# A change to a kernel

A Trainium2 kernel in raw Bass. Each change is traced through the code before it is run; then its result is given, and at the end why.

## The inputs

From the reference program:

~~~python
kernel_name = 'mk_early_fusion_embed_d1_tok_img512_r4_d51876'
~~~

The reference program's inputs, by name, type and shape:

~~~text
x: float32 [64, 96, 96, 3]
x_txt: int32 [64, 32]
L0_tok_conv_w: float32 [16, 16, 15, 128]
L0_tok_conv_b: float32 [128]
L0_tok_gamma: float32 [128]
L0_tok_beta: float32 [128]
L0_tok_dense_w: float32 [128, 128]
L0_tok_dense_b: float32 [128]
L0_txt_bin_embeddings: float32 [51, 128]
L0_txt_w1: float32 [1, 128]
L0_txt_b1: float32 [128]
L0_txt_w2: float32 [128, 128]
L0_txt_b2: float32 [128]
L0_attn_expand: float32 [128, 544]
L0_attn_project: float32 [256, 128]
L0_attn_position_bias_mult: float32 []
L0_ffn_gamma: float32 [128]
L0_ffn_beta: float32 [128]
L0_ffn_Wd: float32 [64, 128, 128]
L0_ffn_spline_bases: float32 [64, 128, 16]
L0_ffn_spline_slopes: float32 [64, 128, 16]
L0_ffn_Wu: float32 [64, 128, 128]
L0_ffn_scale: float32 [64]
~~~

## The kernel

This version passes the check below. Parts that the changes do not touch are left out, as marked.

~~~python
from contextlib import ExitStack
import numpy as np
import concourse.bass as bass
from concourse import mybir
F32 = mybir.dt.float32
BF16 = mybir.dt.bfloat16
I32 = mybir.dt.int32
ALU = mybir.AluOpType
ACT = mybir.ActivationFunctionType
AX = mybir.AxisListType
P = 128
D = 128
B = 64
IMG = 96
PATCH = 16
CH = 3
GRID_W = IMG // PATCH
S_IMG = GRID_W * GRID_W
S_TXT = 32
S = S_IMG + S_TXT
N = B * S
GB = 4
NG = B // GB
GI = GB * S_IMG
HI = GI // 2
GT = GB * S_TXT
GS = GB * S
WIN = PATCH + 2
KCH = 8
KP = (WIN * WIN - 4) * CH // KCH
BINS = 51
NB = BINS - 1
QK = 16
KOFF = 32
E = 64
CL = 8
TPC = E // CL
GRID = 16
T = N // P
TT = 2 * P
NT2 = N // TT
ST = 32
NTILE = -(-(E + (N - E) // ST) // 8) * 8
TI = 8
SI = TI * ST
NI = NTILE // TI
NI_SURE = -(-(N // ST) // TI)
SLOTS = NTILE * ST
LEVELS = GRID.bit_length() - 1
WROW = 2 * D + 2 * GRID
SIG_C = E // NG
EPS_TOK = 1e-3
EPS = 1e-5
HUGE = 3.0e38
RING = 4
WR = 4
ROW = 2 * D + 1
SCL = 2 * D
SC = SLOTS // P
def fixed(g):
    return isinstance(g, int)
def pipelined(eng, n, stages, unroll=2, sure=None, ordered=False):
    if not ordered:
        stages = sorted(stages, key=lambda at: -at[0])
    depth = max(lag for lag, _ in stages)
    head = -(-(depth + unroll) // unroll) * unroll
    rest = ((sure or n) - head) // unroll * unroll + head
    def peeled(i):
        for lag, stage in stages:
            if 0 <= i - lag < n:
                stage(i - lag, (i - lag) % unroll)
    for i in range(head):
        peeled(i)
    with eng.Fori(head // unroll, rest // unroll) as turn:
        for u in range(unroll):
            for lag, stage in stages:
                stage(turn * unroll + (u - lag), (u - lag) % unroll)
    for i in range(rest, n + depth):
        peeled(i)
def free_again(eng, sem, g, slots):
    if not fixed(g) or g >= slots:
        eng.wait_ge(sem, g - slots + 1)
def where_used(eng, tiles, stage):
    def run(g, par):
        if not fixed(g) or g < NI_SURE:
            stage(g, par)
        else:
            with eng.If(tiles > g * TI):
                stage(g, par)
    return run
def spread_to(ap, dim, count):
    ap = ap.unsqueeze(dim)
    return ap.broadcast_to([count if i == dim else n for i, n in enumerate(ap.shape)])
def build(nc, t, out):
    with ExitStack() as ctx:
        def sb(name, shape, dt=F32):
            return ctx.enter_context(nc.sbuf_tensor(name, shape, dt))
        def sem(name):
            return ctx.enter_context(nc.semaphore(name))
        bank = [ctx.enter_context(nc.psum_tensor(f"bank{i}", [P, 512], F32)) for i in range(8)]
        token_rows = nc.dram_tensor("token_rows", (N, ROW), F32).ap()
# ... lines 102 to 104 left out
        before = sb("before", [P, P], BF16)
# ... lines 106 to 118 left out
        bins = sb("bins", [BINS, D])
        x_col = sb("x_col", [GT, NG], I32)
        is0 = sb("is0", [GT, NG])
        not0 = sb("not0", [GT, NG])
        dense = sb("dense", [P, D])
        dense_bias = sb("dense_bias", [P, 1])
# ... lines 125 to 140 left out
        place_of = nxT[:, E * T:2 * E * T]
        big = sb("big", [P, RING * KCH * GI + 5 * KCH * D])
        patches = big[0:KP, 0:RING * KCH * GI].rearrange("p (r k n) -> p r k n", r=RING, k=KCH)
        w5 = big[0:KP, RING * KCH * GI:].rearrange("p (s k) -> p s k", s=5)
        LOOK = 2 * GRID // 2 * SI
        look = big[:, 0:2 * LOOK].rearrange("p (r a k n) -> p r a k n", r=2, a=2, k=GRID // 2)
# ... lines 147 to 194 left out
        s_ld = {k: sem(f"ld_{k}") for k in ("const", "text", "image", "attn", "route")}
        s_patch = [sem(f"patch{i}") for i in range(RING)]
        names = """conv_used fold_done fold_step setup_step mask_ready
            hid_ready enc_mm enc_ready sim_mm top_ready exp_ready prob_step prob_ready pt_mm pt_ready
            emb_mm emb_ready txt_cols
            conv_mm conv_ready ctr_mm ctr_ready var_mm root_ready recip_ready spread_mm norm_ready
            dense_mm img_ready bias_mm bias_ready
            ctr1_mm ctr1_ready var1_mm root1_ready recip1_ready spread1_mm x1_ready nx1_ready hx_ready
            pre_mm gate_ready
# ... lines 204 to 216 left out
        COLS = dict(w1=0, b1=1, b2=2, conv_b=3, tok_gamma=4, tok_beta=5, dense_b=6, ffn_gamma=7, ffn_beta=8)
        def col(name):
            return cols[:, COLS[name]:COLS[name] + 1]
        def cols_of(g, width):
            return bass.ds(g * width, width)
# ... lines 222 to 224 left out
        def _(sp):
# ... lines 226 to 234 left out
            def load_sig(c):
                if c >= WR:
                    sp.wait_ge(s["sig_red"], c - WR + 1)
                sp.dma_start(sig_buf[:, c % WR],
                             t["packs"][c * SIG_C:(c + 1) * SIG_C, :, 0:D].rearrange("e p h -> p e h")
                             ).then_inc(s_sig[c % WR], 16)
            for c in range(WR):
                load_sig(c)
            for g in range(NG):
                if g == RING:
                    for c in range(WR, NG):
                        load_sig(c)
                if g >= RING:
                    sp.wait_ge(s["conv_mm"], g - RING + 1)
                sp.dma_start(patches[:, g % RING], t["patches"][g]).then_inc(s_patch[g % RING], 16)
            for g in range(NT2):
                sp.wait_ge(s["res_out"], g + 1)
                sp.wait_ge(s["scale_ready"], g + 1)
                sp.dma_start(token_rows[g * TT:(g + 1) * TT, :].rearrange("(i p) c -> p i c", p=P),
                             rows[:, 2 * g:2 * g + 2, :]).then_inc(s["rows_stored"], 16)
            sp.wait_ge(s["owner_ready"], 1)
            sp.wait_ge(s["sig_red"], NG)
            def load_packs(g, par):
                free_again(sp, s["y_mm"], g, WR)
                for j in range(TI):
                    e = sp.value_load(owner[0:1, bass.ds(g * TI + j, 1)], min_val=0, max_val=E - 1)
                    sp.dma_start(wts[:, par, j, :], t["packs"][bass.ds(e, 1)].rearrange("e p w -> (e p) w")
                                 ).then_inc(s_wts[par], 16)
            sp.wait_ge(s["used_ready"], 1)
            tiles = sp.value_load(used[0:1, 0:1], min_val=NI_SURE * TI - TI + 1, max_val=NTILE)
            pipelined(sp, NI, [(0, where_used(sp, tiles, load_packs))], unroll=WR, sure=NI_SURE)
            def stored(g, par):
                sp.wait_ge(s_stored[par], 32 * (g // WR + 1))
            for g in range(NI_SURE - WR, NI):
                where_used(sp, tiles, stored)(g, g % WR)
        @block.gpsimd
        def _(pool):
            for name, dst in (("before", before), ("upto", upto), ("ones_bf", ones_bf), ("tie", tie),
                              ("tile_no", tile_no), ("count_up", count_up),
                              ("p_plus1", p_plus1)):
                pool.dma_start(dst[:, :], t[name]).then_inc(s_ld["route"], 16)
            pool.dma_start(scale_row[:, :], t["scale"].partition_broadcast(P)).then_inc(s_ld["route"], 16)
            pool.wait_ge(s_ld["image"], 32)
            for k in range(1, 5):
                if k > 1:
                    pool.wait_ge(s["fold_step"], k - 1)
                pool.tensor_tensor(w5[:, 0, :], w5[:, 0, :], w5[:, k, :], ALU.add
                                   ).then_inc(s["fold_step"] if k < 4 else s["fold_done"], 1)
            def add_norm(g, par):
                pool.wait_ge(s["x1_ready"], g + 1)
                here = hT[:, cols_of(g, TT)]
                pool.tensor_tensor(here, here, s_d[:, par, 0:TT], ALU.add).then_inc(s["hx_ready"], 1)
            pipelined(pool, NT2, [(5, add_norm)])
            def add_res(g, par):
                pool.wait_ge(s["x2_ready"], g + 1)
                free_again(pool, s["turn_mm"], g, 2)
                pool.tensor_tensor(s_e[:, par, 0:TT], h2T[:, cols_of(g, TT)], s_d[:, par, 0:TT],
                                   ALU.add).then_inc(s["res_ready"], 1)
            pipelined(pool, NT2, [(5, add_res)])
            pool.wait_ge(s["rows_stored"], 16 * NT2)
            pool.wait_ge(s["fetch_ready"], 1)
            def fetch(g, par):
                if not fixed(g) or g >= WR:
                    pool.wait_ge(s_stored[par], (g - par) * (32 // WR))
                    pool.sem_inc(s["slot_waited"], 1)
                for k, src in enumerate((fetch_at, store_at)):
                    pool.tensor_copy(at_now[:, par, 2 * k:2 * k + 2], src[:, bass.ds(g * 2, 2)]
                                     ).then_inc(s["index_ready"], 1)
                pool.wait_ge(s["index_ready"], 2 * g + 2)
                pool.sem_inc(s["slot_waited"], 1)
                for a in range(2):
                    pool.indirect_dma_start(
                        rows_in[:, par, a, :], None, token_rows[:, :],
                        bass.IndirectOffsetOnAxis(ap=at_now[:, par, a:a + 1], axis=0)).then_inc(s_rows[par], 16)
            def position(g, par):
                pool.wait_ge(s["prep_step"], 2 * g + 2)
                free_again(pool, s["inside_ready"], g, 2)
                here = frac[:, par % 2]
                pool.tensor_tensor(here, cell_at[:, par % 2], c128[:, 1:2].broadcast_to([P, SI]), ALU.subtract
                                   ).then_inc(s["start_ready"], 1)
                pool.wait_ge(s["start_ready"], g + 1)
                pool.tensor_tensor(here, s_b[:, par % 2, 0:SI], here, ALU.subtract).then_inc(s["frac_ready"], 1)
            def inside_cell(g, par):
                pool.wait_ge(s["look_step"], LEVELS * g + LEVELS)
                pool.wait_ge(s["frac_ready"], g + 1)
                free_again(pool, s["spline_ready"], g, 2)
                pool.tensor_tensor(inside[:, par % 2], frac[:, par % 2], look[:, par % 2, 1, 0], ALU.mult
                                   ).then_inc(s["inside_ready"], 1)
            def store(g, par):
                pool.wait_ge(s["y_ready"], 2 * g + 2)
                here = rows_out[:, par % 2]
                pool.tensor_tensor(here, here, rows_in[:, par, :, D:2 * D], ALU.add).then_inc(s["row_ready"], 1)
                pool.wait_ge(s["row_ready"], g + 1)
                pool.sem_inc(s["row_waited"], 1)
                for a in range(2):
                    pool.indirect_dma_start(
                        out[:, :], bass.IndirectOffsetOnAxis(ap=at_now[:, par, 2 + a:3 + a], axis=0),
                        here[:, a, :], None, bounds_check=N - 1, oob_is_err=False).then_inc(s_stored[par], 16)
            pool.wait_ge(s["used_ready"], 1)
            tiles = pool.value_load(used[0:1, 0:1], min_val=NI_SURE * TI - TI + 1, max_val=NTILE)
            pipelined(pool, NI, [(lag, where_used(pool, tiles, stage)) for lag, stage in
                                 ((2, position), (4, store), (3, inside_cell), (0, fetch))],
                      unroll=WR, sure=NI_SURE, ordered=True)
        @block.scalar
        def _(act):
            for name, dst in (("rel", rel), ("causal", causal), ("veil", veil), ("expand", expand)):
                act.dma_start(dst[:, :], t[name]).then_inc(s_ld["attn"], 16)
            act.dma_start(project[:, :, :], t["project"]).then_inc(s_ld["attn"], 16)
            act.dma_start(pbm[:, :], t["pbm"].partition_broadcast(P)).then_inc(s_ld["attn"], 16)
            act.wait_ge(s_ld["text"], 16 * 6)
            def hidden(g, par):
                free_again(act, s["enc_mm"], g, 2)
                act.activation(s_a[:, par, 0:GT], x_txt[:, cols_of(g, GT)], ACT.Relu, bias=col("b1"),
                               scale=col("w1")).then_inc(s["hid_ready"], 1)
            def encoded(g, par):
                act.wait_ge(s["enc_mm"], g + 1)
                free_again(act, s["sim_mm"], g, 2)
                act.activation(s_b[:, par, 0:GT], bank[6 * par][:, 0:GT], ACT.Identity, bias=col("b2")
                               ).then_inc(s["enc_ready"], 1)
            def exps(g, par):
                act.wait_ge(s["top_ready"], g + 1)
                free_again(act, s["prob_ready"], g, 2)
                act.activation(s_c[:, par, 0:NB], bank[4 + par][:, 0:NB], ACT.Exp, bias=small[:, par, 0:1],
                               accum_out=small[:, par, 1:2]).then_inc(s["exp_ready"], 1)
            def embedded(g, par):
                act.wait_ge(s["emb_mm"], g + 1)
                act.activation(hT[:, cols_of(g, GS)].rearrange("p (b s) -> p b s", s=S)[:, :, S_IMG:S],
                               bank[3][:, 0:GT].rearrange("p (b s) -> p b s", s=S_TXT), ACT.Copy
                               ).then_inc(s["emb_ready"], 1)
            pipelined(act, NG, [(0, hidden), (2, encoded), (4, exps), (6, embedded)])
            def conv_out(g, par):
                act.wait_ge(s["conv_mm"], g + 1)
                free_again(act, s["ctr_mm"], g, 2)
                act.activation(s_a[:, par, 0:GI], bank[0][:, 0:GI], ACT.Identity, bias=col("conv_b")
                               ).then_inc(s["conv_ready"], 1)
            def centred(g, par):
                act.wait_ge(s["ctr_mm"], g + 1)
                free_again(act, s["norm_ready"], g, 2)
                act.activation(s_b[:, par, 0:GI], bank[1][:, 0:GI], ACT.Copy).then_inc(s["ctr_ready"], 1)
                act.activation(s_c[:, par, 0:GI], bank[1][:, 0:GI], ACT.Square).then_inc(s["ctr_ready"], 1)
            def root(g, par):
                act.wait_ge(s["var_mm"], g + 1)
                free_again(act, s["recip_ready"], g, 2)
                act.activation(roots[0:HI, par, 0:2], bank[2][0:HI, 0:2], ACT.Sqrt, bias=eps[0:HI, 0:1]
                               ).then_inc(s["root_ready"], 1)
            def image_out(g, par):
                act.wait_ge(s["dense_mm"], g + 1)
                act.activation(hT[:, cols_of(g, GS)].rearrange("p (b s) -> p b s", s=S)[:, :, 0:S_IMG],
                               bank[4][:, 0:GI].rearrange("p (b s) -> p b s", s=S_IMG), ACT.Identity,
                               bias=dense_bias[:, 0:1]).then_inc(s["img_ready"], 1)
            act.wait_ge(s_ld["attn"], 16 * 6)
            act.activation(mask[:, :], rel[:, :], ACT.Sigmoid, bias=pbm[0:S, :]).then_inc(s["mask_ready"], 1)
            act.wait_ge(s["bias_ready"], 1)
            act.wait_ge(s_ld["const"], 16 * 4)
            pipelined(act, NG, [(0, conv_out), (1, centred), (2, root), (4, image_out)])
            def centred1(g, par):
                act.wait_ge(s["ctr1_mm"], g + 1)
                act.activation(ctr1[:, cols_of(g, TT)], bank[0][:, 0:TT], ACT.Copy).then_inc(s["ctr1_ready"], 1)
                free_again(act, s["var1_mm"], g, 2)
                act.activation(s_c[:, par, 0:TT], bank[0][:, 0:TT], ACT.Square).then_inc(s["ctr1_ready"], 1)
            def root1(g, par):
                act.wait_ge(s["var1_mm"], g + 1)
                free_again(act, s["recip1_ready"], g, 2)
                v = bank[1][:, 0:2]
                act.activation(roots[:, par, 0:2], v, ACT.Sqrt, bias=eps[:, 1:2]).then_inc(s["root1_ready"], 1)
                act.activation(roots[:, par, 2:4], v, ACT.Sqrt, bias=eps[:, 2:3], scale=1.0 + EPS
                               ).then_inc(s["root1_ready"], 1)
            pipelined(act, NT2, [(1, centred1), (3, root1)])
            def gates(g, par):
                act.wait_ge(s["pre_mm"], g + 1)
                act.activation(gate_loc[:, cols_of(g, GS)], bank[4 + par][:, 0:GS], ACT.Gelu
                               ).then_inc(s["gate_ready"], 1)
                act.activation(gate_v[:, cols_of(g, GS)], bank[6 + par][:, 0:GS], ACT.Gelu
                               ).then_inc(s["gate_ready"], 1)
            pipelined(act, NG, [(0, gates)])
            def q_out(g, par):
                act.wait_ge(s["qk_mm"], g + 1)
                free_again(act, s["s_mm"], g, 2)
                act.activation(s_a[0:QK, par], bank[0][0:QK, 0:GS], ACT.Copy).then_inc(s["q_ready"], 1)
            def v_out(g, par):
                act.wait_ge(s["vt_mm"], g + 1)
                free_again(act, s["av_mm"], g, 2)
                act.activation(s_v[0:S, par], bank[3][0:S, :], ACT.Copy).then_inc(s["v_ready"], 1)
            def soft_exp(g, par):
                act.wait_ge(s["shifted_ready"], g + 1)
                act.activation(s_d[0:S, par], s_d[0:S, par], ACT.Exp).then_inc(s["expd_ready"], 1)
            def p_out(g, par):
                act.wait_ge(s["pp_mm"], g + 1)
                free_again(act, s["av_mm"], g, 2)
                act.activation(s_c[0:S, par], bank[5][0:S, 0:GS], ACT.Copy).then_inc(s["pp_ready"], 1)
            def attended(g, par):
                act.wait_ge(s["av_mm"], g + 1)
                free_again(act, s["out_mm"], g, 2)
                act.activation(s_e[:, par], bank[6][:, 0:GS], ACT.Copy).then_inc(s["at_ready"], 1)
            pipelined(act, NG, [(5, attended), (3, v_out), (4, p_out), (2, soft_exp), (0, q_out)], ordered=True)
            def centred2(g, par):
                act.wait_ge(s["ctr2_mm"], g + 1)
                act.activation(ctr2[:, cols_of(g, TT)], bank[0][:, 0:TT], ACT.Copy).then_inc(s["ctr2_ready"], 1)
                free_again(act, s["var2_mm"], g, 2)
                act.activation(s_c[:, par, 0:TT], bank[0][:, 0:TT], ACT.Square).then_inc(s["ctr2_ready"], 1)
            def root2(g, par):
                act.wait_ge(s["var2_mm"], g + 1)
                free_again(act, s["recip2_ready"], g, 2)
                v = bank[1][:, 0:2]
                act.activation(roots[:, par, 0:2], v, ACT.Sqrt, bias=eps[:, 1:2]).then_inc(s["root2_ready"], 1)
                act.activation(roots[:, par, 2:4], v, ACT.Sqrt, bias=eps[:, 2:3], scale=1.0 + EPS
                               ).then_inc(s["root2_ready"], 1)
            def affine(g, par):
                act.wait_ge(s["x2_ready"], g + 1)
                free_again(act, s["turn_mm"], g, 2)
                act.activation(s_c2[:, par], s_xn[:, par], ACT.Identity, bias=col("ffn_beta"),
                               scale=col("ffn_gamma")).then_inc(s["xf_ready"], 1)
                act.wait_ge(s["xf_ready"], g + 1)
                act.activation(signs[:, par], s_c2[:, par], ACT.Sign).then_inc(s["sign_ready"], 1)
            def turned(g, par):
                act.wait_ge(s["turn_mm"], g + 1)
                pair = rows[:, bass.ds(g * 2, 2), :]
                act.activation(pair[:, :, 0:D], bank[4][:, 0:TT].rearrange("p (i d) -> p i d", d=D), ACT.Copy
                               ).then_inc(s["xf_out"], 1)
                act.activation(pair[:, :, D:2 * D], bank[5][:, 0:TT].rearrange("p (i d) -> p i d", d=D), ACT.Copy
                               ).then_inc(s["res_out"], 1)
            s_xn = s_v[:, :, 0:TT]
            s_c2 = s_a[:, :, 0:TT]
            pipelined(act, NT2, [(1, centred2), (3, root2), (5, affine), (7, turned)])
            def x_out(g, par):
                act.wait_ge(s["turn3_mm"], g + 1)
                free_again(act, s["h3_mm"], g, 2)
                act.activation(s_a[:, par % 2, 0:SI], bank[0][:, 0:SI], ACT.Copy).then_inc(s["x3_ready"], 1)
            def cell(g, par):
                act.wait_ge(s["h3_mm"], g + 1)
                free_again(act, s["frac_ready"], g, 2)
                act.activation(s_b[:, par % 2, 0:SI], bank[1][:, 0:SI], ACT.Sigmoid).then_inc(s["cell_ready"], 1)
            def fill(g, par):
                free_again(act, s["spline_ready"], g, 2)
                for a in range(2):
                    tab = wts[:, par, :, 2 * D + a * GRID:2 * D + (a + 1) * GRID:2]
                    act.activation(look[:, par % 2, a].rearrange("p k (j n) -> p k j n", n=ST),
                                   spread_to(tab.rearrange("p j k -> p k j"), 3, ST),
                                   ACT.Copy).then_inc(s["fill_ready"], 1)
            def y_out(g, par):
                act.wait_ge(s["y_mm"], g + 1)
                if not fixed(g) or g >= 2:
                    before_last = (par - 2) % WR
                    act.wait_ge(s_stored[before_last], (g - 2 - before_last) * (32 // WR) + 32)
                for a in range(2):
                    act.activation(rows_out[:, par % 2, a], bank[2][:, a * D:(a + 1) * D], ACT.Copy,
                                   scale=rows_in[:, par, a, SCL:SCL + 1]).then_inc(s["y_ready"], 1)
            act.wait_ge(s["used_ready"], 1)
            tiles = act.value_load(used[0:1, 0:1], min_val=NI_SURE * TI - TI + 1, max_val=NTILE)
            pipelined(act, NI, [(lag, where_used(act, tiles, stage)) for lag, stage in
                                ((0, x_out), (0, cell), (0, fill), (2, y_out))],
                      unroll=WR, sure=NI_SURE, ordered=True)
        @block.tensor
        def _(pe):
            def mm(o, l, r, start=True, stop=True):
                return pe.matmul(o, l, r, start=start, stop=stop)
            pe.wait_ge(s_ld["text"], 16 * 6)
            pe.wait_ge(s_ld["const"], 16 * 4)
            def encode(g, par):
                pe.wait_ge(s["hid_ready"], g + 1)
                free_again(pe, s["enc_ready"], g, 2)
                mm(bank[6 * par][:, 0:GT], w2[:, :], s_a[:, par, 0:GT]).then_inc(s["enc_mm"], 1)
            def similar(g, par):
                pe.wait_ge(s["enc_ready"], g + 1)
                free_again(pe, s["exp_ready"], g, 2)
                mm(bank[4 + par][:, 0:NB], s_b[:, par, 0:GT], bins_t[:, :]).then_inc(s["sim_mm"], 1)
            def turn_p(g, par):
                pe.wait_ge(s["prob_ready"], g + 1)
                free_again(pe, s["pt_ready"], g, 1)
                pe.transpose(bank[2][:, 0:GT], s_d[:, par, 0:P], ident[:, :]).then_inc(s["pt_mm"], 1)
            def embed(g, par):
                pe.wait_ge(s["pt_ready"], g + 1)
                free_again(pe, s["emb_ready"], g, 1)
                mm(bank[3][:, 0:GT], bins[:, :], s_e[0:BINS, par, 0:GT]).then_inc(s["emb_mm"], 1)
            pipelined(pe, NG, [(1, encode), (3, similar), (5, turn_p), (6, embed)])
            pe.wait_ge(s_ld["image"], 32)
            pe.wait_ge(s["emb_ready"], NG)
            mm(bank[7][:, 0:1], dense[:, :], col("tok_beta")).then_inc(s["bias_mm"], 1)
            pe.wait_ge(s["fold_done"], 1)
            folded = w5[:, 0, :].rearrange("p (k n) -> p k n", k=KCH)
            def conv(g, par):
                r = par % RING
                pe.wait_ge(s_patch[r], (g - par) * (16 // RING) + 16)
                free_again(pe, s["conv_ready"], g, 1)
                for k in range(KCH):
                    last = mm(bank[0][:, 0:GI], folded[:, k, :], patches[:, r, k, :], k == 0, k == KCH - 1)
                last.then_inc(s["conv_mm"], 1)
            def centre_y(g, par):
                pe.wait_ge(s["conv_ready"], g + 1)
                if not fixed(g) or g >= 1:
                    pe.wait_ge(s["ctr_ready"], 2 * g)
                mm(bank[1][:, 0:GI], centre[:, :], s_a[:, par % 2, 0:GI]).then_inc(s["ctr_mm"], 1)
            def variance(g, par):
                pe.wait_ge(s["ctr_ready"], 2 * g + 2)
                free_again(pe, s["root_ready"], g, 1)
                for j in range(2):
                    last = mm(bank[2][0:HI, j:j + 1], s_c[:, par % 2, j * HI:(j + 1) * HI], c128[:, 0:1])
                last.then_inc(s["var_mm"], 1)
            def spread(g, par):
                pe.wait_ge(s["recip_ready"], g + 1)
                free_again(pe, s["norm_ready"], g, 1)
                for j in range(2):
                    last = mm(bank[3][:, j * HI:(j + 1) * HI],
                              recips[0:HI, par % 2, j:j + 1].broadcast_to([HI, P]), ident[0:HI, 0:HI])
                last.then_inc(s["spread_mm"], 1)
            def dense_mm(g, par):
                pe.wait_ge(s["norm_ready"], g + 1)
                free_again(pe, s["img_ready"], g, 1)
                mm(bank[4][:, 0:GI], dense[:, :], s_d[:, par % 2, 0:GI]).then_inc(s["dense_mm"], 1)
            pipelined(pe, NG, [(0, conv), (1, centre_y), (2, variance), (3, spread), (4, dense_mm)], unroll=RING)
            pe.wait_ge(s["img_ready"], NG)
            def centre_h(g, par):
                if not fixed(g) or g >= 1:
                    pe.wait_ge(s["ctr1_ready"], 2 * g)
                mm(bank[0][:, 0:TT], centre[:, :], hT[:, cols_of(g, TT)]).then_inc(s["ctr1_mm"], 1)
            def variance1(g, par):
                pe.wait_ge(s["ctr1_ready"], 2 * g + 2)
                if not fixed(g) or g >= 1:
                    pe.wait_ge(s["root1_ready"], 2 * g)
                for j in range(2):
                    last = mm(bank[1][:, j:j + 1], s_c[:, par, j * P:(j + 1) * P], c128[:, 0:1])
                last.then_inc(s["var1_mm"], 1)
            def spread1(g, par):
                pe.wait_ge(s["recip1_ready"], g + 1)
                free_again(pe, s["nx1_ready"], g, 2)
                for a in range(2):
                    for j in range(2):
                        last = mm(bank[2 + 2 * par + a][:, j * P:(j + 1) * P],
                                  recips[:, par, 2 * a + j:2 * a + j + 1].broadcast_to([P, P]), ident[:, :])
                last.then_inc(s["spread1_mm"], 1)
            pipelined(pe, NT2, [(0, centre_h), (2, variance1), (4, spread1)])
            pe.wait_ge(s_ld["attn"], 16 * 6)
            pe.wait_ge(s["nx1_ready"], NT2)
            def gate_mm(g, par):
                if not fixed(g) or g >= 2:
                    pe.wait_ge(s["gate_ready"], 2 * g - 2)
                mm(bank[4 + par][:, 0:GS], expand[:, 2 * P:3 * P], nxT[:, cols_of(g, GS)])
                mm(bank[6 + par][:, 0:GS], expand[:, 3 * P:4 * P], nxT[:, cols_of(g, GS)]
                   ).then_inc(s["pre_mm"], 1)
            pipelined(pe, NG, [(0, gate_mm)])
            pe.wait_ge(s["gate_ready"], 2 * NG)
            def qk_lin(g, par):
                here = nxT[:, cols_of(g, GS)]
                free_again(pe, s["q_ready"], g, 1)
                free_again(pe, s["k_ready"], g, 1)
                mm(bank[0][0:64, 0:GS], expand[:, 4 * P:4 * P + 64], here).then_inc(s["qk_mm"], 1)
                free_again(pe, s["vT_ready"], g, 1)
                mm(bank[1][:, 0:GS], expand[:, 0:P], here)
                mm(bank[2][:, 0:GS], expand[:, P:2 * P], here).then_inc(s["lin_mm"], 1)
            def values_scores(g, par):
                pe.wait_ge(s["vT_ready"], g + 1)
                free_again(pe, s["v_ready"], g, 1)
                for j in range(GB):
                    last = pe.transpose(bank[3][0:S, j * D:(j + 1) * D], s_b[:, par, j * S:(j + 1) * S], ident[:, :])
                last.then_inc(s["vt_mm"], 1)
                pe.wait_ge(s["q_ready"], g + 1)
                pe.wait_ge(s["k_ready"], g + 1)
                if not fixed(g) or g >= 1:
                    pe.wait_ge(s["soft_step"], 2 * g - 1)
                for j in range(GB):
                    at = slice(j * S, (j + 1) * S)
                    last = mm(bank[4][0:S, at], s_a[0:QK, par, at], s_f[0:QK, par, at])
                last.then_inc(s["s_mm"], 1)
            def turn_probs(g, par):
                pe.wait_ge(s["p_ready"], g + 1)
                free_again(pe, s["pp_ready"], g, 1)
                for j in range(GB):
                    at = slice(j * S, (j + 1) * S)
                    last = pe.transpose(bank[5][0:S, at], s_g[0:S, par, at], ident[0:S, 0:S])
                last.then_inc(s["pp_mm"], 1)
            def attend(g, par):
                pe.wait_ge(s["pp_ready"], g + 1)
                pe.wait_ge(s["v_ready"], g + 1)
                free_again(pe, s["at_ready"], g, 1)
                for j in range(GB):
                    at = slice(j * S, (j + 1) * S)
                    last = mm(bank[6][:, at], s_v[0:S, par, j * D:(j + 1) * D], s_c[0:S, par, at])
                last.then_inc(s["av_mm"], 1)
            def project_mm(g, par):
                pe.wait_ge(s["at_ready"], g + 1)
                free_again(pe, s["h2_ready"], g, 1)
                mm(bank[7][:, 0:GS], project[:, 0, :], gate_loc[:, cols_of(g, GS)], True, False)
                mm(bank[7][:, 0:GS], project[:, 1, :], s_e[:, par], False, True).then_inc(s["out_mm"], 1)
            pipelined(pe, NG, [(5, attend), (4, turn_probs), (6, project_mm), (2, values_scores), (0, qk_lin)],
                      ordered=True)
            pe.wait_ge(s["h2_ready"], NG)
            pe.wait_ge(s["sig_ready"], 1)
            def centre_2(g, par):
                if not fixed(g) or g >= 1:
                    pe.wait_ge(s["ctr2_ready"], 2 * g)
                mm(bank[0][:, 0:TT], centre[:, :], h2T[:, cols_of(g, TT)]).then_inc(s["ctr2_mm"], 1)
            def variance2(g, par):
                pe.wait_ge(s["ctr2_ready"], 2 * g + 2)
                if not fixed(g) or g >= 1:
                    pe.wait_ge(s["root2_ready"], 2 * g)
                for j in range(2):
                    last = mm(bank[1][:, j:j + 1], s_c[:, par, j * P:(j + 1) * P], c128[:, 0:1])
                last.then_inc(s["var2_mm"], 1)
            def spread2(g, par):
                pe.wait_ge(s["recip2_ready"], g + 1)
                free_again(pe, s["x2_ready"], g, 1)
                for a in range(2):
                    for j in range(2):
                        last = mm(bank[2 + a][:, j * P:(j + 1) * P],
                                  recips[:, par, 2 * a + j:2 * a + j + 1].broadcast_to([P, P]), ident[:, :])
                last.then_inc(s["spread2_mm"], 1)
            def turn_score(g, par):
# ... lines 642 to 656 left out
                last.then_inc(s["turn_mm"], 1)
            pipelined(pe, NT2, [(0, centre_2), (2, variance2), (4, spread2), (6, turn_score)])
            pe.wait_ge(s["cnt_ready"], 1)
            pe.wait_ge(s_ld["route"], 16 * 8)
# ... lines 661 to 667 left out
            mm(bank[3][:, 0:NTILE], ones_bf[0:E, :], started[:, :]).then_inc(s["route_mm"], 1)
            pe.wait_ge(s["res_out"], NT2)
            for i in range(T):
                pe.wait_ge(s["place_1h"], 1 if i < T // 2 else 2)
                last = mm(bank[4][:, 0:2 * SC], place_1h[:, i, :], col_tok[:, i, :], i == 0, i == T - 1)
            last.then_inc(s["token_mm"], 1)
            def turn_rows(g, par):
                pe.wait_ge(s_rows[par], (g - par) * (32 // WR) + 32)
                free_again(pe, s["x3_ready"], g, 1)
                for a in range(2):
                    last = pe.transpose(bank[0][:, a * P:(a + 1) * P], rows_in[:, par, a, 0:D], ident[:, :])
                last.then_inc(s["turn3_mm"], 1)
            def down(g, par):
                pe.wait_ge(s_wts[par], (g - par) * (16 * TI // WR) + 16 * TI)
                pe.wait_ge(s["x3_ready"], g + 1)
                free_again(pe, s["cell_ready"], g, 1)
                for j in range(TI):
                    at = slice(j * ST, (j + 1) * ST)
                    last = mm(bank[1][:, at], wts[:, par, j, 0:D], s_a[:, par % 2, at])
                last.then_inc(s["h3_mm"], 1)
            def up(g, par):
                pe.wait_ge(s["spline_ready"], g + 1)
                if not fixed(g) or g >= 1:
                    pe.wait_ge(s["y_ready"], 2 * g)
                for j in range(TI):
                    a, q = j // 4, j % 4
                    last = mm(bank[2][q * ST:(q + 1) * ST, a * D:(a + 1) * D],
                              s_c[:, par % 2, j * ST:(j + 1) * ST], wts[:, par, j, D:2 * D])
                last.then_inc(s["y_mm"], 1)
            pe.wait_ge(s["used_ready"], 1)
            tiles = pe.value_load(used[0:1, 0:1], min_val=NI_SURE * TI - TI + 1, max_val=NTILE)
            pipelined(pe, NI, [(lag, where_used(pe, tiles, stage)) for lag, stage in
                               ((0, turn_rows), (0, down), (2, up))],
                      unroll=WR, sure=NI_SURE, ordered=True)
        @block.vector
        def _(dve):
# ... lines 704 to 709 left out
            def top(g, par):
                dve.wait_ge(s["sim_mm"], g + 1)
                dve.tensor_reduce(small[:, par, 0:1], bank[4 + par][:, 0:NB], AX.X, ALU.max, negate=True
                                  ).then_inc(s["top_ready"], 1)
            def probs(g, par):
                dve.wait_ge(s["exp_ready"], g + 1)
                free_again(dve, s["pt_mm"], g, 2)
                dve.reciprocal(small[:, par, 2:3], small[:, par, 1:2]).then_inc(s["prob_step"], 1)
                dve.tensor_copy(s_d[:, par, 0:1], is0[:, bass.ds(g, 1)]).then_inc(s["prob_step"], 1)
                dve.tensor_copy(small[:, par, 3:4], not0[:, bass.ds(g, 1)]).then_inc(s["prob_step"], 1)
                dve.wait_ge(s["prob_step"], 3 * g + 3)
                dve.tensor_scalar(s_d[:, par, 1:BINS], s_c[:, par, 0:NB], small[:, par, 2:3],
                                  small[:, par, 3:4], ALU.mult, ALU.mult).then_inc(s["prob_ready"], 1)
            def p_out(g, par):
                dve.wait_ge(s["pt_mm"], g + 1)
                free_again(dve, s["emb_mm"], g, 2)
                dve.tensor_copy(s_e[0:BINS, par, 0:GT], bank[2][0:BINS, 0:GT]).then_inc(s["pt_ready"], 1)
            def sum_wd(g, par):
                dve.wait_ge(s_sig[par], (g - par) * (16 // WR) + 16)
                dve.tensor_reduce(sig_sum[:, bass.ds(g * SIG_C, SIG_C)], sig_buf[:, par], AX.X, ALU.add
                                  ).then_inc(s["sig_red"], 1)
            pipelined(dve, NG, [(3, lambda g, par: top(g, par % 2)), (4, lambda g, par: probs(g, par % 2)),
                                (5, lambda g, par: p_out(g, par % 2)), (4, sum_wd)], unroll=WR)
            dve.wait_ge(s["sig_red"], NG)
            def sign_of(dst, src, scratch):
                n = sign_of.n
                dve.tensor_scalar(scratch, src, 0.0, None, ALU.is_lt).then_inc(s["sig_step"], 1)
                dve.tensor_scalar(dst, src, 0.0, None, ALU.is_gt).then_inc(s["sig_step"], 1)
                dve.wait_ge(s["sig_step"], n + 2)
                dve.tensor_tensor(dst, dst, scratch, ALU.subtract).then_inc(s["sig_step"], 1)
                dve.wait_ge(s["sig_step"], n + 3)
                sign_of.n = n + 4
            sign_of.n = 0
            scr = keys[:, 0, 0:E]
            sign_of(sig_tile[:, :], sig_sum[:, :], scr)
            dve.tensor_reduce(sig_clsum[:, :], sig_tile[:, :].rearrange("p (c j) -> p c j", j=TPC), AX.X,
                              ALU.add).then_inc(s["sig_step"], 1)
            dve.wait_ge(s["sig_step"], 4)
            sign_of(sig_cl[:, :], sig_clsum[:, :], scr[:, 0:CL])
            dve.tensor_scalar(w_tile[:, :], sig_tile[:, :], float(TPC), None, ALU.mult).then_inc(s["sig_step"], 1)
            dve.tensor_scalar(w_cl[:, :].rearrange("p (c j) -> p c j", j=TPC),
                              spread_to(sig_cl[:, :], 2, TPC), CL * 4096.0, None, ALU.mult
                              ).then_inc(s["sig_ready"], 1)
            dve.wait_ge(s["sig_ready"], 1)
            dve.wait_ge(s["bias_mm"], 1)
            dve.tensor_tensor(dense_bias[:, :], bank[7][:, 0:1], col("dense_b"), ALU.add
                              ).then_inc(s["bias_ready"], 1)
            dve.wait_ge(s["mask_ready"], 1)
            dve.tensor_tensor(mask[:, :], mask[:, :], causal[:, :], ALU.mult).then_inc(s["setup_step"], 1)
            dve.wait_ge(s["setup_step"], 4)
            dve.tensor_tensor(mask[:, :], mask[:, :], veil[:, :], ALU.add).then_inc(s["setup_step"], 1)
            def recip(g, par):
                dve.wait_ge(s["root_ready"], g + 1)
                free_again(dve, s["spread_mm"], g, 2)
                dve.reciprocal(recips[0:HI, par, 0:2], roots[0:HI, par, 0:2]).then_inc(s["recip_ready"], 1)
            def norm(g, par):
                dve.wait_ge(s["spread_mm"], g + 1)
                dve.wait_ge(s["ctr_ready"], 2 * g + 2)
                free_again(dve, s["dense_mm"], g, 2)
                dve.scalar_tensor_tensor(out=s_d[:, par, 0:GI], in0=s_b[:, par, 0:GI], scalar=col("tok_gamma"),
                                         in1=bank[3][:, 0:GI], op0=ALU.mult, op1=ALU.mult
                                         ).then_inc(s["norm_ready"], 1)
            pipelined(dve, NG, [(2, recip), (3, norm)])
            def recip1(g, par):
                dve.wait_ge(s["root1_ready"], 2 * g + 2)
                free_again(dve, s["spread1_mm"], g, 2)
                dve.reciprocal(recips[:, par, 0:4], roots[:, par, 0:4]).then_inc(s["recip1_ready"], 1)
            def norm1(g, par):
                dve.wait_ge(s["spread1_mm"], g + 1)
                dve.wait_ge(s["ctr1_ready"], 2 * g + 2)
                free_again(dve, s["hx_ready"], g, 2)
                dve.tensor_tensor(s_d[:, par, 0:TT], ctr1[:, cols_of(g, TT)], bank[2 + 2 * par][:, 0:TT], ALU.mult).then_inc(s["x1_ready"], 1)
                dve.tensor_tensor(nxT[:, cols_of(g, TT)], ctr1[:, cols_of(g, TT)], bank[3 + 2 * par][:, 0:TT], ALU.mult
                                  ).then_inc(s["nx1_ready"], 1)
            pipelined(dve, NT2, [(3, recip1), (4, norm1)])
            dve.wait_ge(s["hx_ready"], NT2)
            def kv(g, par):
                dve.wait_ge(s["qk_mm"], g + 1)
                free_again(dve, s["s_mm"], g, 2)
                dve.tensor_copy(s_f[0:QK, par], bank[0][KOFF:KOFF + QK, 0:GS]).then_inc(s["k_ready"], 1)
                dve.wait_ge(s["lin_mm"], g + 1)
                loc = gate_loc[:, cols_of(g, GS)]
                dve.tensor_tensor(loc, loc, bank[1][:, 0:GS], ALU.mult).then_inc(s["loc_ready"], 1)
                free_again(dve, s["vt_mm"], g, 2)
                dve.tensor_tensor(s_b[:, par], gate_v[:, cols_of(g, GS)], bank[2][:, 0:GS], ALU.mult
                                  ).then_inc(s["vT_ready"], 1)
            def shifted(g, par):
                dve.wait_ge(s["s_mm"], g + 1)
                x = s_d[0:S, par].rearrange("p (b k) -> p b k", k=S)
                free_again(dve, s["p_ready"], g, 2)
                dve.scalar_tensor_tensor(out=x, in0=bank[4][0:S, 0:GS].rearrange("p (b k) -> p b k", k=S),
                                         scalar=float(QK) ** -0.5,
                                         in1=spread_to(mask[:, :], 1, GB),
                                         op0=ALU.mult, op1=ALU.add).then_inc(s["soft_step"], 1)
                dve.wait_ge(s["soft_step"], 2 * g + 1)
                dve.tensor_reduce(small[0:S, par, 0:GB], x, AX.X, ALU.max).then_inc(s["soft_step"], 1)
                dve.wait_ge(s["soft_step"], 2 * g + 2)
                dve.tensor_tensor(x, x, spread_to(small[0:S, par, 0:GB], 2, S), ALU.subtract
                                  ).then_inc(s["shifted_ready"], 1)
            def normalised(g, par):
                dve.wait_ge(s["expd_ready"], g + 1)
                x = s_d[0:S, par].rearrange("p (b k) -> p b k", k=S)
                dve.tensor_reduce(small[0:S, par, 4:8], x, AX.X, ALU.add).then_inc(s["sum_step"], 1)
                dve.wait_ge(s["sum_step"], 2 * g + 1)
                dve.reciprocal(small[0:S, par, 4:8], small[0:S, par, 4:8]).then_inc(s["sum_step"], 1)
                dve.wait_ge(s["sum_step"], 2 * g + 2)
                free_again(dve, s["pp_mm"], g, 2)
                dve.tensor_tensor(s_g[0:S, par].rearrange("p (b k) -> p b k", k=S), x,
                                  spread_to(small[0:S, par, 4:8], 2, S), ALU.mult
                                  ).then_inc(s["p_ready"], 1)
            def add_out(g, par):
                dve.wait_ge(s["out_mm"], g + 1)
                dve.tensor_tensor(h2T[:, cols_of(g, GS)], hT[:, cols_of(g, GS)], bank[7][:, 0:GS], ALU.add
                                  ).then_inc(s["h2_ready"], 1)
            pipelined(dve, NG, [(3, normalised), (6, add_out), (2, shifted), (0, kv)], ordered=True)
            def recip2(g, par):
                dve.wait_ge(s["root2_ready"], 2 * g + 2)
                free_again(dve, s["spread2_mm"], g, 2)
                dve.reciprocal(recips[:, par, 0:4], roots[:, par, 0:4]).then_inc(s["recip2_ready"], 1)
            def norm2(g, par):
                dve.wait_ge(s["spread2_mm"], g + 1)
                dve.wait_ge(s["ctr2_ready"], 2 * g + 2)
                free_again(dve, s["res_ready"], g, 2)
                dve.tensor_tensor(s_d[:, par, 0:TT], ctr2[:, cols_of(g, TT)], bank[2][:, 0:TT], ALU.mult)
                free_again(dve, s["xf_ready"], g, 2)
                dve.tensor_tensor(s_v[:, par, 0:TT], ctr2[:, cols_of(g, TT)], bank[3][:, 0:TT], ALU.mult
                                  ).then_inc(s["x2_ready"], 1)
# ... lines 837 to 852 left out
            dve.wait_ge(s_ld["route"], 16 * 8)
            pipelined(dve, NT2, [(3, recip2), (4, norm2), (7, choose)])
            dve.wait_ge(s["choice_ready"], NT2)
            with nc.allow_low_precision("counts up to T are exact in bfloat16"):
                dve.tensor_reduce(cnt[:, :], onehot, AX.X, ALU.add).then_inc(s["cnt_ready"], 1)
# ... lines 858 to 879 left out
            def by_expert(ap):
                return ap.rearrange("p (e i) -> p e i", i=T)
# ... lines 882 to 920 left out
            def predicated_after(signal, count):
                dve.wait_ge(signal, count)
                dve.sem_inc(s["wait_carried"], 1)
            low = 23 - LEVELS
            def add_one(g, par):
                dve.wait_ge(s["cell_ready"], g + 1)
                dve.tensor_scalar(plus1[:, par % 2], s_b[:, par % 2, 0:SI], 1.0, 2.0 - 2.0 ** -23, ALU.add, ALU.min
                                  ).then_inc(s["prep_step"], 1)
            def split(g, par):
                dve.wait_ge(s["prep_step"], 2 * g + 1)
                whole = plus1[:, par % 2].bitcast(I32)
                for b in range(LEVELS):
                    dve.tensor_scalar(bits[:, par % 2, b], whole, 1 << (low + b), None, ALU.bitwise_and)
                free_again(dve, s["frac_ready"], g, 2)
                dve.tensor_scalar(cell_at[:, par % 2].bitcast(I32), whole, -(1 << low), None, ALU.bitwise_and
                                  ).then_inc(s["prep_step"], 1)
            def halve_first(g, par):
                dve.wait_ge(s["prep_step"], 2 * g + 2)
                predicated_after(s["fill_ready"], 2 * g + 2)
                for a in range(2):
                    tab = wts[:, par, :, 2 * D + a * GRID + 1:2 * D + (a + 1) * GRID:2]
                    last = dve.copy_predicated(
                        look[:, par % 2, a].rearrange("p k (j n) -> p k j n", n=ST),
                        spread_to(bits[:, par % 2, 0].rearrange("p (j n) -> p j n", n=ST), 1, GRID // 2),
                        spread_to(tab.rearrange("p j k -> p k j"), 3, ST))
                last.then_inc(s["look_step"], 1)
            def halve(b):
                def run(g, par):
                    predicated_after(s["look_step"], LEVELS * g + b)
                    step = 1 << b
                    both = look[:, par % 2].rearrange("p a k n -> p (a k) n")
                    lo, hi = both[:, 0::step, :], both[:, step // 2::step, :]
                    dve.copy_predicated(lo, spread_to(bits[:, par % 2, b], 1, lo.shape[1]), hi
                                        ).then_inc(s["look_step"], 1)
                return run
            def value(g, par):
                dve.wait_ge(s["inside_ready"], g + 1)
                free_again(dve, s["y_mm"], g, 2)
                dve.scalar_tensor_tensor(out=s_c[:, par % 2, 0:SI], in0=inside[:, par % 2], scalar=float(GRID),
                                         in1=look[:, par % 2, 0, 0], op0=ALU.mult, op1=ALU.add
                                         ).then_inc(s["spline_ready"], 1)
            dve.wait_ge(s["used_ready"], 1)
            tiles = dve.value_load(used[0:1, 0:1], min_val=NI_SURE * TI - TI + 1, max_val=NTILE)
            pipelined(dve, NI, [(lag, where_used(dve, tiles, stage)) for lag, stage in
                                ((1, halve_first), (2, value), (1, halve(1)), (0, add_one), (1, halve(2)),
                                 (0, split), (1, halve(3)))], unroll=WR, sure=NI_SURE, ordered=True)
def _layout(x, x_txt, L0_tok_conv_w, L0_tok_conv_b, L0_tok_gamma, L0_tok_beta, L0_tok_dense_w, L0_tok_dense_b,
            L0_txt_bin_embeddings, L0_txt_w1, L0_txt_b1, L0_txt_w2, L0_txt_b2, L0_attn_expand, L0_attn_project,
# ... lines 969 to 975 left out
    win = np.stack([rows[k] for k in keep])
    win = win.transpose(0, 4, 1, 2, 3).reshape(KCH, KP, NG, GI)
    patches = np.ascontiguousarray(win.transpose(2, 1, 0, 3))
    w = a(L0_tok_conv_w)
# ... lines 980 to 997 left out
    return dict(
        patches=patches, w5=w5, w2=a(L0_txt_w2), bins=bins, bins_t=bins[1:].T, cols=np.stack([a(v) for v in vectors], 1),
        x_row=a(x_txt).reshape(B * S_TXT), x_col=a(x_txt).reshape(NG, GT).T, dense=a(L0_tok_dense_w),
        expand=expand, project=a(L0_attn_project).reshape(2, P, D).transpose(1, 0, 2),
        pbm=a(L0_attn_position_bias_mult).reshape(1), scale=a(L0_ffn_scale), packs=packs,
        ident=np.eye(P, dtype=np.float32),
        centre=(np.eye(P) - 1.0 / P).astype(np.float32),
        c128=np.tile(np.array([1.0 / P, 1.0], np.float32), (P, 1)),
        eps=np.tile(np.array([EPS_TOK, EPS, EPS * EPS], np.float32), (P, 1)),
# ... lines 1007 to 1009 left out
        before=np.triu(np.ones((P, P)), 1).astype(bf), upto=np.triu(np.ones((E, E))).astype(bf),
        ones_bf=np.ones((P, P)).astype(bf),
        tie=np.tile(((CL - 1 - e // TPC) * 4096 + (TPC - 1 - e % TPC)).astype(np.float32), (P, 1)),
        count_up=np.tile(np.arange(P, dtype=np.float32), (P, 1)),
        p_plus1=np.arange(1, P + 1, dtype=np.float32).reshape(P, 1),
        tile_no=np.tile(np.arange(NTILE, dtype=np.float32), (E, 1)),
    )
def kernel(**inputs):
    import concourse.bacc as bacc
    from concourse.bass_utils import run_bass_kernel_spmd
    arrays = {f"in_{k}": np.ascontiguousarray(v) for k, v in _layout(**inputs).items()}
    nc = bacc.Bacc("TRN2", target_bir_lowering=False, num_devices=1)
    t = {k[3:]: nc.dram_tensor(k, v.shape, mybir.dt.from_np(v.dtype), kind="ExternalInput").ap()
         for k, v in arrays.items()}
    out = nc.dram_tensor("out", (N, D), F32, kind="ExternalOutput").ap()
    build(nc, t, out)
    r = run_bass_kernel_spmd(nc, [arrays], core_ids=[0])
    return r.results[0]["out"].reshape(B, S, D)
~~~

## The check

Each version is built for the chip and then run in the instruction-level simulator with its race detector on. The run must end, and the outputs must be finite and agree with the reference within bounds. A version can fail by a data race, a semaphore race, a deadlock, NaN or inf, wrong values, a read of memory that it has not written, or a refusal by the build. The simulator fills memory that was never written with NaN and refuses most reads of bytes that still belong to an earlier tile.

## Change 1, to the kernel above

~~~diff
--- before.py
+++ after.py
@@ -386,7 +386,7 @@
             act.activation(mask[:, :], rel[:, :], ACT.Sigmoid, bias=pbm[0:S, :]).then_inc(s["mask_ready"], 1)
             act.wait_ge(s["bias_ready"], 1)
             act.wait_ge(s_ld["const"], 16 * 4)
-            pipelined(act, NG, [(0, conv_out), (1, centred), (2, root), (4, image_out)])
+            pipelined(act, NG, [(1, conv_out), (3, centred), (5, root), (8, image_out)])
             def centred1(g, par):
                 act.wait_ge(s["ctr1_mm"], g + 1)
                 act.activation(ctr1[:, cols_of(g, TT)], bank[0][:, 0:TT], ACT.Copy).then_inc(s["ctr1_ready"], 1)
@@ -541,7 +541,7 @@
                 pe.wait_ge(s["norm_ready"], g + 1)
                 free_again(pe, s["img_ready"], g, 1)
                 mm(bank[4][:, 0:GI], dense[:, :], s_d[:, par % 2, 0:GI]).then_inc(s["dense_mm"], 1)
-            pipelined(pe, NG, [(0, conv), (1, centre_y), (2, variance), (3, spread), (4, dense_mm)], unroll=RING)
+            pipelined(pe, NG, [(0, conv), (2, centre_y), (4, variance), (6, spread), (7, dense_mm)], unroll=RING)
             pe.wait_ge(s["img_ready"], NG)
             def centre_h(g, par):
                 if not fixed(g) or g >= 1:
@@ -769,7 +769,7 @@
                 dve.scalar_tensor_tensor(out=s_d[:, par, 0:GI], in0=s_b[:, par, 0:GI], scalar=col("tok_gamma"),
                                          in1=bank[3][:, 0:GI], op0=ALU.mult, op1=ALU.mult
                                          ).then_inc(s["norm_ready"], 1)
-            pipelined(dve, NG, [(2, recip), (3, norm)])
+            pipelined(dve, NG, [(5, recip), (6, norm)])
             def recip1(g, par):
                 dve.wait_ge(s["root1_ready"], 2 * g + 2)
                 free_again(dve, s["spread1_mm"], g, 2)
~~~

### Trace

1. The diff has three hunks; each alters only lags.
 - ACT: conv_out, centred, root, image_out go from 0, 1, 2, 4 to 1, 3, 5, 8. Touches banks 0, 1, 2, 4, s_a, s_b, s_c, roots, hT; semaphores conv_ready, ctr_ready, root_ready, img_ready.
 - PE: conv, centre_y, variance, spread, dense_mm go from 0, 1, 2, 3, 4 to 0, 2, 4, 6, 7. Touches banks 0 to 4 and the conv_mm, ctr_mm, var_mm, spread_mm, dense_mm counts.
 - DVE: recip, norm go from 2, 3 to 5, 6. Touches recips, s_d, recip_ready, norm_ready.

2. Loop ranges. NG = 64/4 = 16. `head = -(-(depth + unroll) // unroll) * unroll` gives ACT (8+2) = 10, PE ceil(11/4)*4 = 12, DVE 8. `rest` is 16 on each, and the tail runs to n + depth. In the PE loop turn 3 gives dense_mm g = 12-7 = 5 with parity (0-7)%4 = 1 = 5%4. Indices and parities stay right, and all of 0..15 run on each stage. The first eight or more trips are unrolled with fixed g.

3. Order inside a trip: none of these calls passes `ordered=True`, so stages are sorted by falling lag. ACT trip i: image_out(i-8), root(i-5), centred(i-3), conv_out(i-1). PE trip i: dense_mm(i-7), spread(i-6), variance(i-4), centre_y(i-2), conv(i). DVE trip i: norm(i-6), recip(i-5). Each engine's waits sit in its own instruction stream, so a blocked wait holds what follows it there.

4. ACT hunk: does conv_out still meet conv? conv(0) runs in PE trip 0 and gives conv_mm = 1. ACT trip 1 runs conv_out(0), giving conv_ready = 1. PE conv(1) has `free_again(pe, s["conv_ready"], g, 1)`, needing 1, which arrives. Bank 0 is read before it is rewritten. conv_out(2) needs ctr_mm >= 1, from centre_y(0) in PE trip 2, ahead of conv(2). This chain closes.

5. First trips, centred. centred(0) in ACT trip 3 needs ctr_mm 1; centred(1) in trip 4 needs ctr_mm 2. centre_y(1) in PE trip 3 needs conv_ready 2 and ctr_ready 2, both reachable. centre_y(2) in PE trip 4 needs ctr_ready 4, i.e. centred(1), also reachable because g < 2 there carries no norm_ready wait. So centred(0) and centred(1) leave ctr_ready = 4.

6. Trip 5, ACT. root(0) needs var_mm 1: variance(0) is in PE trip 4 and needs ctr_ready 2, so it runs. root_ready becomes 1. Next is centred(2): ctr_mm 3 is met by centre_y(2), and then `free_again(act, s["norm_ready"], g, 2)` with g = 2 waits for norm_ready >= 1.

7. Who gives norm_ready 1? Only norm(0), which has `dve.wait_ge(s["spread_mm"], g + 1)`, so it needs spread(0). Its lag is now 6: spread(0) stands in PE trip 6. recip(0) on DVE trip 5 can run, as root(0) is done; it does not supply spread_mm.

8. Can PE reach trip 6? PE trip 5 holds variance(1), centre_y(3), conv(5). variance(1) needs ctr_ready 4 and root_ready 1, both met. centre_y(3) needs conv_ready 4: conv_out(3) is in ACT trip 4, already issued. It then runs `pe.wait_ge(s["ctr_ready"], 2 * g)`, that is ctr_ready >= 6. Only centred increments ctr_ready, twice per group, so 6 needs centred(2) complete.

9. The cycle: centred(2) waits for norm(0); norm(0) waits for spread(0); spread(0) stands behind centre_y(3) on PE; centre_y(3) waits for centred(2). ctr_ready stands at 4 and norm_ready at 0. Generally centre_y(g+1) falls in PE trip g+3 and spread(g-2) in trip g+4. With the old lags they were trips g+2 and g+1, so spread came first; the change swaps them.

10. Could another engine break it? gpsimd is past fold_done and awaits x1_ready; it increments neither count. The sync engine's loads affect only s_patch here. No timing releases it.

11. DVE hunk and the remaining buffers: does anything race before the stop? s_b and s_c slots 0 and 1 are written once each; bank 1 is rewritten by centre_y(1) and (2) only after ctr_ready 2 and 4; variance(1) rewrites bank 2 after root_ready 1. image_out and dense_mm are never reached. Nothing unordered appears.

12. Weighing: the one fault is certain on every schedule, at group 2 of the image phase, well before any output. The forecast is a deadlock among ACT, PE and DVE.

Verdict before the run: it deadlocks (chance of passing: 2 in 100).

### Result

The version deadlocked.

~~~text
DeadlockException: Deadlock detected!
simulate(): machine quiescent with 14 timeline(s) still parked — deadlock:
  Core 0: ACT waits for DVE, DVE waits for PE, PE waits for ACT.
  The program has branches, so an instruction said to be still to come may never run.
  Core 0: ACT is stuck at I-3568 (Activation, kernel.py:373): norm_ready (Sem135) is 0 and must be >= 1. DVE I-7187 (TensorScalarPtr, kernel.py:769) would add 1, but comes 1 instruction after I-7186, where DVE is stuck; 9 more instructions would add to it.
  Core 0: DVE is stuck at I-7186 (EventSemaphore, just before kernel.py:769): spread_mm (Sem134) is 0 and must be >= 1. PE I-4948 (Matmult, kernel.py:490) would add 1, but comes 11 instructions after I-4935, where PE is stuck; 15 more instructions would add to it.
  Core 0: PE is stuck at I-4935 (Matmult, kernel.py:490): ctr_ready (Sem130) is 4 and must be >
~~~

## Trying a fix

Step 9 of the trace holds. The message shows its cycle: ACT at norm_ready 0, needing 1; DVE at spread_mm 0, needing 1; PE at ctr_ready 4, its required count cut off. A repair must put spread(0) ahead of centre_y(3) on PE; lag 5 for spread does so.

~~~diff
--- before.py
+++ after.py
@@ -542,5 +542,5 @@
                 free_again(pe, s["img_ready"], g, 1)
                 mm(bank[4][:, 0:GI], dense[:, :], s_d[:, par % 2, 0:GI]).then_inc(s["dense_mm"], 1)
-            pipelined(pe, NG, [(0, conv), (2, centre_y), (4, variance), (6, spread), (7, dense_mm)], unroll=RING)
+            pipelined(pe, NG, [(0, conv), (2, centre_y), (4, variance), (5, spread), (7, dense_mm)], unroll=RING)
             pe.wait_ge(s["img_ready"], NG)
             def centre_h(g, par):
~~~

In PE trip 5 spread(0) now precedes centre_y(3). It needs recip(0), then root(0), then variance(0) of trip 4, all before the waits that stuck. In general centred(g), norm(g-2), spread(g-2) and centre_y(g+1) no longer close a circle. Depth stays 7 and head 12, so parities hold. Buffers keep their waits; the early ctr_ready increments follow the counted ones through centre_y. A hidden second fault looks unlikely. Chance of passing: 94 in 100.

The patched version passed the check.

The run confirms that moving spread alone, to lag 5, ends the deadlock; the patched version was not run on a chip. The patch cures the fault without new waits: PE issues spread before the centre_y of three groups later. It gives up one trip of the change's distance between variance and spread; every other new lag stays. The word "must" in the try is too strict. It holds for the two slots of `s_b` and the single bank 1 that the code uses; with a third slot, centred(2) would not wait for norm(0) (not run).

## Why change 1 failed

The rule comes from the two slots of `s_b`, the single bank 1 that centre_y rewrites, and the sorted stages: spread(g) must precede centre_y(g+3) on PE, so its lag may exceed centre_y's by at most 3. Before the change lags 3 and 1 kept it. With the new lags on ACT, conv(g+5) must follow spread(g) too: it waits for conv_out(g+4), which ACT issues after centred(g+2). Lag 5 for spread meets both bounds. On a chip the wait cycle would remain (not run): the Trainium skill makes ScalarE and VectorE queues strict FIFO, keeps matmuls in program order, and names unsatisfiable waits as a cause of hangs.

The trace in hindsight. The forecast was right, by the real cause; steps 6 to 9 decided it and hold. The failing run settles step 10's question: no other engine released the cycle. The patched version bears out step 9's point about order: with the other new lags left in place, putting spread first on PE was enough. Step 11's finding of no earlier race agrees with the failing run, which stopped on the deadlock. The waits and lags that steps 6 to 9 use are all printed; step 11 also leans on buffer allocations that are left out.

To carry over. When stage lags of pipelines on several engines are changed while the buffers keep their slots, list each engine's in-order stages per trip and check that the stage freeing a slot (here spread, through norm) is issued before any stage on the same engine that waits for that slot's next writer or for work that stands behind that writer.
